# A change to a kernel

A Trainium2 kernel in raw Bass. Each change is traced through the code before it is run; then its result is given, and at the end why.

## The inputs

From the reference program:

~~~python
kernel_name = 'mk_seq_postln_d1_jaxref_r2_9bd3cb'
~~~

The reference program's inputs, by name, type and shape:

~~~text
L0_attn_x: float32 [4, 2048, 512]
L0_attn_band_importance: float32 [1, 1024]
L0_attn_Wq: float32 [512, 512]
L0_attn_bq: float32 [512]
L0_attn_Wk: float32 [512, 512]
L0_attn_bk: float32 [512]
L0_attn_Wv: float32 [512, 512]
L0_attn_bv: float32 [512]
L0_attn_Wo: float32 [512, 512]
L0_attn_bo: float32 [512]
L0_attn_gamma: float32 [512]
L0_attn_beta: float32 [512]
L0_ffn_weight: float32 [512, 512]
~~~

## The kernel

This version passes the check below. Parts that the changes do not touch are left out, as marked.

~~~python
from contextlib import ExitStack
import numpy as np
import concourse.bass as bass
from concourse import mybir
ALU = mybir.AluOpType
ACT = mybir.ActivationFunctionType
AX = mybir.AxisListType
F32 = mybir.dt.float32
F32R = mybir.dt.float32r
BF16 = mybir.dt.bfloat16
P = 128
NB, L, D = 4, 2048, 512
NH, HD = 16, 32
LBAND = 1024
TOPK = 3
HG = 4
NG = NH // HG
NS = NB * NG
IC = D // P
QB = 512
NQB = L // QB
NKC = L // P
UNITS = HG * (QB // P) * NQB
SCALE = 1.0 / float(np.sqrt(HD))
LN_EPS = 1e-5
MASKED = -2.0 ** 80
# ... lines 27 to 50 stand in the diff
def pair_steps(eng, step):
    step(0, 0, True, False)
    step(1, 1, True, True)
    with eng.Fori(0, (NPAIR - 2) // 2) as i:
        for par in range(2):
# ... lines 56 to 62 stand in the diff
            return ctx.enter_context(nc.sbuf_tensor(name, shape, dt))
# ... lines 64 to 74 stand in the diff
        wq = sb("wq", [P, IC, P])
        bias = sb("bias", [P, 3 * NG])
        hi = sb("hi", [P, 2, QB], F32R)
        lo = sb("lo", [P, 2, QB], F32R)
        umax = sb("umax", [P, UNITS // NQB, NQB])
        negm = sb("negm", [P, HG * NQB])
        msplit = sb("msplit", [P, 2 * HG * NQB])
        mhi = sb("mhi", [P, HG * NQB], F32R)
        mrow = sb("mrow", [2 * HG * NQB, P], F32R)
        ident = sb("ident", [P, P])
        identb = sb("identb", [P, P], BF16)
        ones = sb("ones", [P, P])
        hadm = sb("hadm", [P, P])
        ternT = sb("ternT", [P, IC, D], BF16)
        wscale = sb("wscale", [P, D])
        small = sb("small", [P, 64])
        band_buf = vst[0:1].rearrange("p a c d -> p (a c d)")[:, 0:2 * (LBAND + 8)].rearrange("p (a n) -> p a n", a=2)
        stats = sb("stats", [P, 2 * TPG, 6])
        mv = sb("mv", [P, 2 * TPG, 2])
        lnv = sb("lnv", [P, 2 * TPG, 4])
        qsc = sb("qsc", [P, TPG, 4])
        rows = prob[:].rearrange("p a b c -> p (a b) c")
# ... lines 97 to 99 left out
        tR = [[rows[:, 8 + 2 * i + t, :] for t in range(2)] for i in range(2)]
        tC = [hi[:, t, :].bitcast(F32) for t in range(2)]
# ... lines 102 to 115 stand in the diff
        band_row = rows[0:1, 8:10, :].rearrange("p a n -> p (a n)")
        band_all = band_buf[0:1, 0, :]
# ... lines 118 to 124 stand in the diff
        had_ld = sem("had_ld")
        bias_ld = sem("bias_ld")
        mask_ld = sem("mask_ld")
        wkv_ld = sem("wkv_ld")
# ... lines 129 to 135 stand in the diff
        c_st = sem("c_st")
        stk_ones = sem("stk_ones")
# ... lines 138 to 144 left out
        tern_c = sem("tern_c")
        kproj = sem("kproj")
        vproj = sem("vproj")
        qproj = sem("qproj")
        k_hi = sem("k_hi")
        k_lo = sem("k_lo")
        v_cp = sem("v_cp")
        q_hi = sem("q_hi")
        q_lo = sem("q_lo")
        msc = sem("msc")
        mred = sem("mred")
# ... lines 156 to 158 left out
        mcp = sem("mcp")
        sc = sem("sc")
        ex = sem("ex")
# ... lines 162 to 168 stand in the diff
        c_xb = sem("c_xb")
        c_xg = sem("c_xg")
# ... lines 171 to 187 left out
        k_stk = [sem("k_stk0"), sem("k_stk1")]
        xk_ld = [sem("xk_ld0"), sem("xk_ld1")]
        c_ldc = [sem(f"c_ldc{t}") for t in range(TPG)]
        c_ldx = [sem(f"c_ldx{t}") for t in range(TPG)]
# ... lines 192 to 249 stand in the diff
                        .then_inc(c_ldc[t], 16)
                def load_rows(k, t):
                    sp.dma_start(tX[t], x[bass.ds(b * L + k * (TPG * P) + t * P, P), :]).then_inc(c_ldx[t], 16)
# ... lines 253 to 260 left out
                def store(k, par, former=True):
                    if former:
                        sp.wait_ge(c_st, (b * NPAIR + k) * (TPG * 16))
                    for t in range(TPG):
                        sp.wait_ge(c_o, (b * NPAIR + k) * TPG + t + 1)
                        sp.dma_start(out[bass.ds(b * L + k * (TPG * P) + t * P, P), :], tA[par][t]).then_inc(c_st, 16)
# ... lines 267 to 280 left out
                wait_alone(sp, c_st, (b + 1) * (NPAIR * TPG * 16), passed)
            sp.dma_start(rows[0:1, 8:10, :], band.rearrange("a (b n) -> a b n", b=2)).then_inc(band_ld, 16)
            sp.dma_start(rows[:, 0:4, :], w_ffn.rearrange("(c p) n -> p c n", p=P)).then_inc(wf_ld, 16)
            load_w(wkv[:, 0], 1, 0).then_inc(wkv_ld, 16)
            load_w(wkv[:, 1], 2, 0).then_inc(wkv_ld, 16)
            load_w(wq[:], 0, 0).then_inc(wq_ld, 16)
            sp.dma_start(bias[:], bqkv).then_inc(bias_ld, 16)
            load_x(xk[:, 0], 0, 0).then_inc(xk_ld[0], 16)
            load_x(xk[:, 1], 0, 1).then_inc(xk_ld[1], 16)
            load_x(xq[:], 0, 0).then_inc(xq_ld, 16)
            sp.dma_start(hadm[:], had).then_inc(had_ld, 16)
            sp.sem_inc(cst, 16)
            sp.wait_ge(stk_ones, 4)
# ... lines 294 to 423 stand in the diff
                    def output_projection(t):
                        pe.wait_ge(c_ldc[t], (g + 1) * 16)
                        if tail:
                            pe.wait_ge(c_n1, g * TPG)
                        for h in range(NG):
                            mm = nc.tensor.matmul(ps_wo[t], tC[t][:, h * P:(h + 1) * P], wo_sb[:, h, :],
                                                  start=h == 0, stop=h == NG - 1)
                        mm.then_inc(c_wo, 1)
                    if head:
                        output_projection(0)
                    if tail:
                        for t in range(TPG):
                            pe.wait_ge(c_w, (g - 1) * TPG + t + 1)
                            for c in range(IC):
                                mm = nc.tensor.transpose(ps_t[t][:, c * P:(c + 1) * P], w[t][:, c * P:(c + 1) * P], ident[:])
                            mm.then_inc(c_wt, 1)
                            pe.wait_ge(c_wtc, (g - 1) * TPG + t + 1)
                            for c in range(IC):
                                mm = nc.tensor.matmul(ps_h[t][:, c * P:(c + 1) * P], a[t][:, c * P:(c + 1) * P], hadm[:],
                                                      start=True, stop=True)
                            mm.then_inc(c_h, 1)
                    if head:
                        output_projection(1)
                    if tail:
                        for t in range(TPG):
                            pe.wait_ge(c_q, (g - 1) * TPG + t + 1)
                            for c in range(IC):
                                mm = nc.tensor.transpose(ps_t[t].bitcast(BF16)[:, c * P:(c + 1) * P],
                                                         a[t].bitcast(BF16)[:, c * P:(c + 1) * P], identb[:])
                            mm.then_inc(c_qt, 1)
                        for t in range(TPG):
                            pe.wait_ge(c_qtc, (g - 1) * TPG + t + 1)
                            for c in range(IC):
                                mm = nc.tensor.matmul(ps_h[t], w[t].bitcast(BF16)[:, c * P:(c + 1) * P], ternT[:, c, :],
                                                      start=c == 0, stop=c == IC - 1)
                            mm.then_inc(c_ffn, 1)
                pair_steps(pe, step)
            pe.wait_ge(idf, 5)
# ... lines 462 to 531 stand in the diff
                    a, w = tA[1 - par], tW[1 - par]
                    former = (g - 1) * TPG
# ... lines 534 to 537 left out
                    if tail:
                        for t in range(TPG):
                            if not head:
                                act.wait_ge(c_st, (former - TPG) * 16)
                            act.wait_ge(c_wt, former + t + 1)
                            nc.scalar.activation(a[t], ps_t[t], ACT.Copy).then_inc(c_wtc, 1)
                        for t in range(TPG):
                            act.wait_ge(c_q1, former + t + 1)
                            act.wait_ge(c_h, former + t + 1)
                            nc.scalar.activation(a[t].bitcast(BF16)[:, 0:D], w[t], ACT.Copy, bias=-MAGIC).then_inc(c_q, 1)
                    if head:
                        roots(chain + 1, slice(0, TPG))
                    if tail:
                        for t in range(TPG):
                            act.wait_ge(c_qt, former + t + 1)
                            act.wait_ge(c_q, former + t + 1)
                            nc.scalar.activation(w[t].bitcast(BF16)[:, 0:D], ps_t[t].bitcast(BF16)[:, 0:D],
                                                 ACT.Copy).then_inc(c_qtc, 1)
                    roots(chain + 1 + head, slice(0 if head else TPG, 2 * TPG if tail else TPG))
                pair_steps(act, step)
            act.sem_inc(oz_cp, 1)
# ... lines 559 to 603 stand in the diff
                nc.vector.tensor_copy(mhi[:], negm[:]).then_inc(mstep, 1)
# ... lines 605 to 617 stand in the diff
                    g = b * NPAIR + k
# ... lines 619 to 622 left out
                    steps = [0]
                    def mark(ins):
                        steps[0] += 1
                        ins.then_inc(c_dve, 1)
                        return steps[0]
                    def own(k):
                        dve.wait_ge(c_dve, base + k)
                    def statistics(col, src):
                        k = mark(nc.vector.bn_stats(stats[:, col, :], src))
                        wait_alone(dve, c_dve, base + k, passed)
                        return mark(nc.vector.bn_aggr(mv[:, col, :], stats[:, col, :]))
                    def inverse_roots(last, number, cols):
                        own(last)
                        nc.vector.tensor_scalar(lnv[:, cols, 0], mv[:, cols, 1], LN_EPS, None, ALU.add).then_inc(c_ve, 1)
# ... lines 637 to 652 left out
                    if tail:
# ... lines 654 to 662 left out
                        for t in range(TPG):
                            own(mark(nc.vector.tensor_scalar(w0[t], ps_h[t], qsc[:, t, 2:3], 7.0, ALU.mult, ALU.min)))
                            nc.vector.tensor_scalar(w0[t], w0[t], -8.0, MAGIC, ALU.max, ALU.add).then_inc(c_q1, 1)
# ... lines 666 to 683 left out
                    if head:
                        for t in range(TPG):
                            normal(t, r[t]).then_inc(c_x1, 1)
                        for t in range(TPG):
                            dve.wait_ge(c_x1, g * TPG + t + 1)
                            a, s, half = r[t], tS[t], D // 2
# ... lines 690 to 707 left out
            nc.vector.tensor_reduce(band_s[:, 0:1], band_row, AX.X, ALU.max, negate=True).then_inc(band_mx, 1)
# ... lines 709 to 715 left out
            nc.vector.tensor_scalar(qmask[:, 0:LBAND], band_all2[:, 0:LBAND], FOUND, MASKED, ALU.is_equal, ALU.mult)\
                .then_inc(mask_ok, 1)
            dve.wait_ge(wf_ld, 16)
            step(nc.vector.tensor_reduce(small[:, 0:IC], wf, AX.X, ALU.add, apply_absolute_value=True))
            step(nc.vector.tensor_scalar(small[:, 0:IC], small[:, 0:IC], 1.0 / D, 1e-5, ALU.mult, ALU.max))
            step(nc.vector.tensor_scalar(small[:, 4:4 + IC], small[:, 0:IC], 0.5, None, ALU.mult))
            step(nc.vector.tensor_scalar(small[:, 8:8 + IC], small[:, 0:IC], -0.5, None, ALU.mult))
            dve.wait_ge(idf, 5)
            for oc in range(IC):
                step(nc.vector.tensor_scalar(neg, wf[:, oc], small[:, 8 + oc:9 + oc], None, ALU.is_lt))
                step(nc.vector.scalar_tensor_tensor(out=ternb[:, oc], in0=wf[:, oc], scalar=small[:, 4 + oc:5 + oc], in1=neg,
                                                    op0=ALU.is_gt, op1=ALU.subtract))
                ins = nc.vector.tensor_scalar(diag[:, oc * P:(oc + 1) * P], ident[:], small[:, oc:oc + 1], None, ALU.mult)
                if oc < IC - 1:
                    step(ins)
# ... lines 731 to 766 stand in the diff
                wait_alone(pool, c_par, (b + 1) * 64, passed)
                def add_bias(k, t, par):
                    pool.wait_ge(c_ldx[t], (b * NPAIR + k + 1) * 16)
                    nc.gpsimd.tensor_tensor(tR[par][t], tX[t], bob, ALU.add).then_inc(c_xb, 1)
                def add_beta(k, t):
                    pool.wait_ge(c_xb, (b * NPAIR + k) * TPG + t + 1)
                    nc.gpsimd.tensor_tensor(tS[t], tX[t], bet, ALU.add).then_inc(c_xg, 1)
                def step(k, par, more=True):
                    g = b * NPAIR + k
                    for t in range(TPG):
                        pool.wait_ge(c_n1, g * TPG + t + 1)
                        pool.wait_ge(c_xg, g * TPG + t + 1)
                        nc.gpsimd.tensor_tensor(tR[par][t], tR[par][t], gam, ALU.mult).then_inc(c_ng, 1)
# ... lines 780 to 791 left out
                with pool.Fori(0, (NPAIR - 2) // 2) as i:
# ... lines 793 to 801 left out
            pool.wait_ge(idf, 4)
# ... lines 803 to 821 stand in the diff
           L0_attn_Wo, L0_attn_bo, L0_attn_gamma, L0_attn_beta, L0_ffn_weight):
# ... lines 823 to 825 left out
    x = np.asarray(L0_attn_x).reshape(NB * L, D)
# ... lines 827 to 829 left out
    def interleave(a):
        return a.reshape(-1, NG, HG, HD).transpose(0, 1, 3, 2).reshape(a.shape)
    wq, wk, wv = (np.asarray(w).T for w in (L0_attn_Wq, L0_attn_Wk, L0_attn_Wv))
    bq, bk, bv = (np.asarray(v) for v in (L0_attn_bq, L0_attn_bk, L0_attn_bv))
    arrays = {
        "x": x,
        "xT": x.T,
# ... lines 837 to 852 left out
~~~

## The check

Each version is built for the chip and then run in the instruction-level simulator with its race detector on. The run must end, and the outputs must be finite and agree with the reference within bounds. A version can fail by a data race, a semaphore race, a deadlock, NaN or inf, wrong values, a read of memory that it has not written, or a refusal by the build. The simulator fills memory that was never written with NaN and refuses most reads of bytes that still belong to an earlier tile. The race detector takes semaphore waits and drains, with what follows from them, as order. Queue order serves between TensorE's matmuls and transposes, except in the row-tile case below; on another engine it does not order a compute instruction's write after an earlier compute instruction's read, whatever the distance. It also counts as data races, when nothing orders them, two engines on one PSUM bank and 32-partition quadrant, reads included; two matmuls from different row tiles of one tiling mode into one bank and quadrant; and two Pool instructions in which different Q7 cores both read or both write the same 16 partitions, the cores being counted from each operand's start partition. A wait on an engine's compute instruction covers its earlier compute instructions. Most reads of SBUF or PSUM bytes last written under another tensor's name are refused, padding included.

## Change 1, to the kernel above

~~~diff
--- before.py
+++ after.py
@@ -27,24 +27,32 @@
 MAGIC = 1.5 * 2.0 ** 23
 RMASK, RM0, RSTACK, RALL = 96, 97, 97, 99
 PAD, FOUND = -5.0, -7.0
-NPB = 4
+NPB = 6
 NSTK = 3 * 16
-POOL_CHUNKS = [0, 1, 2, 4, 5, 7, 8, 10, 11]
-NADD = len(POOL_CHUNKS) - 1
-ADD_OF = {c: max(i - 1, 0) for i, c in enumerate(POOL_CHUNKS)}
-PE_FIRST = next(c for c in range(NKC) if c not in POOL_CHUNKS)
-FIRST_UNITS = 1
+NBLK = NG * NQB
+NSB, NMB = 3, 3
+PE_SUMS = [2, 5, 8, 11, 14, 15]
+POOL_SUMS = [c for c in range(NKC) if c not in PE_SUMS]
+NADD = len(POOL_SUMS) - 1
+ADD_OF = {c: max(i - 1, 0) for i, c in enumerate(POOL_SUMS)}
+UNIT_CHUNKS = range(1, 14)
 TPG = 2
 NPAIR = L // P // TPG
 CHAINS = 2 * NPAIR + 1
 D_FIRST, D_BOTH, D_LAST = 28, 42, 19
 D_BATCH = D_FIRST + (NPAIR - 1) * D_BOTH + D_LAST
-def unit_steps():
-    places = [(c, i) for c in range(FIRST_UNITS, NKC - 1) for i in ((0, 1, 2, 2) if c in POOL_CHUNKS else (0, 1, 1, 2, 2, 3))]
-    steps = {}
+def unit_places():
+    places = {c: [[], [], [], []] for c in range(NKC)}
     for u in range(UNITS):
-        steps.setdefault(places[u * len(places) // UNITS], []).append(u)
-    return steps
+        c, k = divmod(u * 5 * len(UNIT_CHUNKS) // UNITS, 5)
+        places[UNIT_CHUNKS[c]][min(k, 3)].append(u)
+    return places
+def former_chunk(c):
+    if c >= NPB:
+        return c - NPB, False
+    return max(k for k in range(NKC) if k % NPB == c), True
+def block_of(eng, b, i):
+    return eng.Fori(b * NBLK + i, b * NBLK + i + 1)
 def wait_alone(eng, sem, value, passed):
     eng.wait_ge(sem, value)
     eng.sem_inc(passed, 1)
@@ -56,7 +64,7 @@
             step(i * 2 + (2 + par), par, True, True)
     step(NPAIR, 0, False, True)
 def build(nc, x, xT, wT, bqkv, woT, w_ffn, band, gamma, beta, bo, had, out):
-    units_at = unit_steps()
+    units_at = unit_places()
     ctxT = nc.dram_tensor("ctxT_dram", (NS, P, L), F32, kind="Internal").ap()
     with ExitStack() as ctx:
         def sb(name, shape, dt=F32):
@@ -64,11 +72,12 @@
         def sem(name):
             return ctx.enter_context(nc.semaphore(name))
         kst = [sb(f"kst{i}", [P, HG, L], F32R) for i in range(2)]
-        qcur = sb("qcur", [P, NQB, HG, QB], F32R)
-        qnew = sb("qnew", [P, HG, QB], F32R)
+        qst = [sb(f"qst{i}", [P, HG, QB], F32R) for i in range(2)]
         vst = sb("vst", [P, 2, NKC, P])
         prob = sb("prob", [P, NPB, HG, QB])
         acc = sb("acc", [P, HG, QB])
+        obuf = sb("obuf", [P, QB])
+        zinv = sb("zinv", [P, QB])
         xk = sb("xk", [P, 2, IC, QB])
         xq = sb("xq", [P, IC, QB])
         wkv = sb("wkv", [P, 2, IC, P])
@@ -102,14 +111,14 @@
         tX = [lo[:, t, :].bitcast(F32) for t in range(2)]
         wo_sb = vst[:, 1].rearrange("p c d -> p (c d)").rearrange("p (g n) -> p g n", g=IC)
         gam, bet, bob = acc[:, 0, :], acc[:, 1, :], acc[:, 2, :]
-        ps_s = ctx.enter_context(nc.psum_tensor("ps_s", [P, HG, QB], F32))
+        ps_s = ctx.enter_context(nc.psum_tensor("ps_s", [P, NSB, QB], F32))
         ps_o = ctx.enter_context(nc.psum_tensor("ps_o", [P, QB], F32))
         ps_z = ctx.enter_context(nc.psum_tensor("ps_z", [P, QB], F32))
-        ps_m = ctx.enter_context(nc.psum_tensor("ps_m", [P, 2, QB], F32))
+        ps_m = ctx.enter_context(nc.psum_tensor("ps_m", [P, NMB, QB], F32))
         ps_wo = [ps_s[:, t, :] for t in range(2)]
-        ps_h = [ps_s[:, 2 + t, :] for t in range(2)]
+        ps_h = [ps_s[:, 2, :], ps_m[:, 2, :]]
         ps_t = [ps_o[:, :], ps_z[:, :]]
-        zbuf, obuf = (prob[:, (NKC - 1) % NPB, h, :] for h in (2, 3))
+        ps_tern = [ps_s[:, 0, :], ps_s[:, 1, :], ps_s[:, 2, :], ps_m[:, 2, :]]
         wf = rows[:, 0:4, :]
         ternb = rows[:, 4:6, :].rearrange("p a n -> p (a n)").bitcast(BF16).rearrange("p (c n) -> p c n", c=IC)
         neg, diag = rows[:, 6, :], rows[:, 7, :]
@@ -118,7 +127,7 @@
         band_e, band_e_pad = band_all[:, 0:LBAND], band_all[:, LBAND:]
         band_all2 = band_buf[0:1, 1, :]
         band_s = small[0:1, 16:32]
-        qmask = qnew[0:1].rearrange("p h x -> p (h x)")
+        qmask = qst[0][0:1].rearrange("p h x -> p (h x)")
         passed = sem("passed")
         band_ld = sem("band_ld")
         wf_ld = sem("wf_ld")
@@ -129,7 +138,6 @@
         wq_ld = sem("wq_ld")
         xq_ld = sem("xq_ld")
         q_stk = sem("q_stk")
-        q_copy = sem("q_copy")
         q_cur = sem("q_cur")
         cst = sem("cst")
         c_par = sem("c_par")
@@ -162,7 +170,7 @@
         pv = sem("pv")
         padd = sem("padd")
         zdone = sem("zdone")
-        zinv = sem("zinv")
+        zrec = sem("zrec")
         oz_cp = sem("oz_cp")
         cnorm = sem("cnorm")
         cbias = sem("cbias")
@@ -192,58 +200,56 @@
         block = ctx.enter_context(nc.Block())
         @block.sync
         def _(sp):
-            def load_x(dst, stage, blk):
-                b = (stage >> 2) & (NB - 1)
-                return sp.dma_start(dst, xT.rearrange("(c p) t -> p c t", p=P)[:, :, bass.ds(b * L + blk * QB, QB)])
-            def load_w(dst, which, stage):
-                g = stage & (NG - 1)
-                return sp.dma_start(dst, wT[which].rearrange("(c p) n -> p c n", p=P)[:, :, bass.ds(g * P, P)])
+            def batch_of(b, blk):
+                return b if blk < NBLK else (b + 1) & (NB - 1)
+            def load_x(dst, batch, blk):
+                return sp.dma_start(dst, xT.rearrange("(c p) t -> p c t", p=P)[:, :, bass.ds(batch * L + blk * QB, QB)])
+            def load_w(dst, which, g):
+                return sp.dma_start(dst, wT[which].rearrange("(c p) n -> p c n", p=P)[:, :, g * P:(g + 1) * P])
             def stack(dst, parts, done):
                 for r, part in enumerate(parts):
                     sp.dma_start(dst[HD * r:HD * r + HD].bitcast(F32), part.bitcast(F32)).then_inc(done, 16)
-            def keys(stage, par):
+            def keys(stage, b, s):
+                par = s % 2
                 for t in range(NQB):
                     wait_alone(sp, vproj, stage * NQB + t + 1, passed)
                     if t < 2:
-                        load_x(xk[:, t], stage, t + 2).then_inc(xk_ld[t], 16)
+                        load_x(xk[:, t], batch_of(b, s * NQB), t + 2).then_inc(xk_ld[t], 16)
                     else:
-                        load_x(xk[:, t - 2], stage + 1, t - 2).then_inc(xk_ld[t - 2], 16)
+                        load_x(xk[:, t - 2], batch_of(b, (s + 1) * NQB), t - 2).then_inc(xk_ld[t - 2], 16)
                     sp.wait_ge(k_hi, stage * NQB + t + 1)
                     sp.wait_ge(k_lo, stage * NQB + t + 1)
                     stack(kst[par][:, :, t * QB:(t + 1) * QB], (hi[:, t % 2], lo[:, t % 2], hi[:, t % 2]),
                           k_stk[t % 2])
-                load_w(wkv[:, 0], 1, stage + 1).then_inc(wkv_ld, 16)
-                load_w(wkv[:, 1], 2, stage + 1).then_inc(wkv_ld, 16)
-            def queries(f):
+                load_w(wkv[:, 0], 1, (s + 1) % NG).then_inc(wkv_ld, 16)
+                load_w(wkv[:, 1], 2, (s + 1) % NG).then_inc(wkv_ld, 16)
+            def queries(f, b, k):
                 sp.wait_ge(q_hi, f + 1)
                 sp.wait_ge(q_lo, f + 1)
-                stack(qnew[:], (hi[:, 0], hi[:, 0], lo[:, 0]), q_stk)
-                load_x(xq[:], (f + 1) >> 2, (f + 1) & 3).then_inc(xq_ld, 16)
-                load_w(wq[:], 0, (f + 1) >> 2).then_inc(wq_ld, 16)
-            def copy(f, j):
-                sp.wait_ge(q_stk, (f + 1) * NSTK)
-                sp.dma_start(qcur[0:RMASK, bass.ds(j, 1)].rearrange("p a h x -> p (a h x)").bitcast(F32),
-                             qnew[0:RMASK].rearrange("p h x -> p (h x)").bitcast(F32)).then_inc(q_copy, 16)
-                wait_alone(sp, q_copy, (f + 1) * 16, passed)
-            def maxima(f, j):
+                stack(qst[k % 2], (hi[:, 0], hi[:, 0], lo[:, 0]), q_stk)
+                load_x(xq[:], batch_of(b, k + 1), (k + 1) % NQB).then_inc(xq_ld, 16)
+                load_w(wq[:], 0, (k + 1) // NQB % NG).then_inc(wq_ld, 16)
+            def maxima(f, k):
                 sp.wait_ge(mcp, f + 1)
                 for r in range(2):
-                    row = qcur[RM0 + r:RM0 + r + 1, bass.ds(j, 1)].rearrange("p a h x -> p (a h x)")
+                    row = qst[k % 2][RM0 + r:RM0 + r + 1].rearrange("p h x -> p (h x)")
                     sp.dma_start(row.bitcast(F32), mrow[HG * NQB * r:HG * NQB * (r + 1), :].bitcast(F32)).then_inc(q_cur, 16)
-            def store_context(n, stage, j):
+            def store_context(n, i, stage):
                 wait_alone(sp, cbias, n + 1, passed)
-                sp.dma_start(ctxT[bass.ds(stage, 1), :, bass.ds(j * QB, QB)].rearrange("s p l -> p (s l)"), obuf)\
+                j = i % NQB
+                sp.dma_start(ctxT[bass.ds(stage, 1), :, j * QB:(j + 1) * QB].rearrange("s p l -> p (s l)"), obuf[:])\
                     .then_inc(cst, 16)
             def tokens(b):
-                wait_alone(sp, pv, (b + 1) * (NG * NQB * NKC), passed)
-                sp.wait_ge(cst, (b + 1) * (NG * NQB * 16) + 16)
+                wait_alone(sp, pv, (b + 1) * (NBLK * NKC) + NKC, passed)
+                sp.wait_ge(zdone, (b + 1) * NBLK + 1)
+                sp.wait_ge(cst, (b + 1) * (NBLK * 16) + 16)
                 sp.dma_start(wo_sb, woT.rearrange("(g p) n -> p g n", p=P)).then_inc(c_par, 16)
                 sp.dma_start(gam, gamma.partition_broadcast(P)).then_inc(c_par, 16)
                 sp.dma_start(bet, beta.partition_broadcast(P)).then_inc(c_par, 16)
                 sp.dma_start(bob, bo.partition_broadcast(P)).then_inc(c_par, 16)
                 for t in range(2):
                     sp.wait_ge(k_stk[t], (b * NG + NG + 1) * (2 * NSTK))
-                sp.wait_ge(q_stk, (b * (NG * NQB) + NG * NQB + NQB + 1) * NSTK)
+                sp.wait_ge(q_stk, (b * NBLK + NBLK + 2) * NSTK)
                 def load_context(k, t):
                     sp.dma_start(tC[t].rearrange("p (g n) -> p g n", g=NG),
                                  ctxT.rearrange("s p l -> p s l")[:, bass.ds(b * NG, NG), bass.ds(k * (TPG * P) + t * P, P)])\
@@ -294,130 +300,118 @@
             sp.wait_ge(mask_ok, 2)
             for par in range(2):
                 for h in range(HG):
-                    sp.dma_start(kst[par][RMASK:RMASK + 1, h].bitcast(F32),
-                                 qnew[0:1].rearrange("p h x -> p (h x)").bitcast(F32)).then_inc(mask_ld, 16)
+                    sp.dma_start(kst[par][RMASK:RMASK + 1, h].bitcast(F32), qmask.bitcast(F32)).then_inc(mask_ld, 16)
             sp.wait_ge(mask_ld, 2 * HG * 16)
-            keys(0, 0)
-            queries(0)
-            with sp.Fori(0, NQB) as j:
-                copy(j, j)
-                queries(j + 1)
-                maxima(j, j)
+            keys(0, 0, 0)
+            queries(0, 0, 0)
+            maxima(0, 0)
+            queries(1, 0, 1)
             with sp.Fori(0, NB) as b:
-                with sp.Fori(0, NG // 2) as half:
-                    for par in range(2):
-                        stage = b * NG + half * 2 + par
-                        keys(stage + 1, 1 - par)
-                        with sp.Fori(0, NQB) as j:
-                            n = stage * NQB + j
-                            wait_alone(sp, sc, (n + 1) * (2 * NKC), passed)
-                            copy(n + NQB, j)
-                            queries(n + (NQB + 1))
-                            maxima(n + NQB, j)
-                            store_context(n, stage, j)
+                for i in range(NBLK):
+                    with block_of(sp, b, i) as n:
+                        s = i // NQB
+                        if i % NQB == 0:
+                            keys((n >> 2) + 1, (n >> 4) & (NB - 1), s + 1)
+                        maxima(n + 1, i + 1)
+                        wait_alone(sp, sc, (n + 1) * (HG * NKC), passed)
+                        queries(n + 2, (n >> 4) & (NB - 1), i + 2)
+                        store_context(n, i, (n >> 2) & (NS - 1))
                 tokens(b)
             sp.wait_ge(c_st, NS * NQB * 16)
             sp.wait_ge(wkv_ld, (NS + 2) * 32)
-            sp.wait_ge(wq_ld, ((NS + 1) * NQB + 2) * 16)
-            sp.wait_ge(xq_ld, ((NS + 1) * NQB + 2) * 16)
-            sp.wait_ge(q_cur, (NS + 1) * NQB * 32)
+            sp.wait_ge(wq_ld, (NS * NQB + 3) * 16)
+            sp.wait_ge(xq_ld, (NS * NQB + 3) * 16)
+            sp.wait_ge(q_cur, (NS * NQB + 1) * 32)
             for t in range(2):
                 sp.wait_ge(xk_ld[t], (NS + 1) * 32 + 16)
         @block.tensor
         def _(pe):
-            def keys(stage, par, first=False):
+            def keys(stage, n=None):
                 pe.wait_ge(wkv_ld, (stage + 1) * 32)
                 for t in range(NQB):
                     pe.wait_ge(xk_ld[t % 2], stage * 32 + (t // 2 + 1) * 16)
                     if t > 0:
                         pe.wait_ge(k_lo, stage * NQB + t)
-                    elif not first:
-                        pe.wait_ge(q_lo, stage * NQB + 1)
+                    elif n is not None:
+                        pe.wait_ge(q_lo, n + 2)
                     for c in range(IC):
                         mm = nc.tensor.matmul(ps_m[:, 0, :], wkv[:, 0, c], xk[:, t % 2, c], start=c == 0, stop=c == IC - 1)
                     mm.then_inc(kproj, 1)
                     if t > 0:
                         pe.wait_ge(v_cp, stage * NQB + t)
-                    elif not first:
-                        pe.wait_ge(mcp, stage * NQB)
+                    elif n is not None:
+                        pe.wait_ge(mcp, n + 1)
                     for u in range(QB // P):
                         for c in range(IC):
                             mm = nc.tensor.matmul(ps_m[:, 1, u * P:(u + 1) * P], xk[:, t % 2, c, u * P:(u + 1) * P],
                                                   wkv[:, 1, c], start=c == 0, stop=c == IC - 1)
                     mm.then_inc(vproj, 1)
-            def queries(f, first=False):
+                pe.wait_ge(k_lo, (stage + 1) * NQB)
+                pe.wait_ge(v_cp, (stage + 1) * NQB)
+            def queries(f):
                 pe.wait_ge(wq_ld, (f + 1) * 16)
                 pe.wait_ge(xq_ld, (f + 1) * 16)
-                if first:
-                    pe.wait_ge(k_lo, NQB)
-                else:
-                    pe.wait_ge(mred, f * UNITS)
                 for c in range(IC):
                     mm = nc.tensor.matmul(ps_m[:, 0, :], wq[:, c], xq[:, c], start=c == 0, stop=c == IC - 1)
                 mm.then_inc(qproj, 1)
-            def unit(u, f, stage, par, first=False):
+            def unit(u, f, k, stage=None):
                 if u == 0:
                     pe.wait_ge(q_stk, (f + 1) * NSTK)
-                    for t in range(2):
-                        pe.wait_ge(k_stk[t], (stage + 1) * (2 * NSTK))
-                    pe.wait_ge(v_cp, (stage + 1) * NQB)
-                elif u == 1 and not first:
-                    pe.wait_ge(mcp, f)
-                elif u >= 2:
-                    pe.wait_ge(mred, f * UNITS + u - 1)
+                    if stage is not None:
+                        for t in range(2):
+                            pe.wait_ge(k_stk[t], (stage + 1) * (2 * NSTK))
+                elif u >= NMB:
+                    pe.wait_ge(mred, f * UNITS + u - NMB + 1)
                 m, kb = divmod(u, NQB)
                 h, qt = divmod(m, QB // P)
-                nc.tensor.matmul(ps_m[:, u % 2, :], qnew[0:RSTACK, h, qt * P:(qt + 1) * P],
-                                 kst[par][0:RSTACK, h, kb * QB:(kb + 1) * QB], start=True, stop=True).then_inc(msc, 1)
+                nc.tensor.matmul(ps_m[:, u % NMB, :], qst[k % 2][0:RSTACK, h, qt * P:(qt + 1) * P],
+                                 kst[k // NQB % 2][0:RSTACK, h, kb * QB:(kb + 1) * QB], start=True, stop=True).then_inc(msc, 1)
             def maxima_to_rows(f, first=False):
                 if not first:
                     pe.wait_ge(q_cur, f * 32)
                 pe.wait_ge(mneg, f + 1)
                 nc.tensor.transpose(ps_m[0:2 * HG * NQB, 1, 0:P], msplit[:], ident[:]).then_inc(mtr, 1)
-            def scores(c, p, par, j):
-                for h in (2 * p, 2 * p + 1):
-                    mm = nc.tensor.matmul(ps_s[:, h, :], kst[par][0:RALL, h, c * P:(c + 1) * P],
-                                          qcur[0:RALL, bass.ds(j, 1), h, :].rearrange("p a x -> p (a x)"),
-                                          start=True, stop=True)
-                mm.then_inc(sc, 1)
+            def score(n, i, c, h, head=False):
+                if c == 0 and h == 0:
+                    pe.wait_ge(q_cur, (n + 1) * 32)
+                if not head or h >= NSB:
+                    pe.wait_ge(ex, n * (HG * NKC) + (HG * c + h - NSB + 1))
+                nc.tensor.matmul(ps_s[:, (i * HG * NKC + HG * c + h) % NSB, :], kst[i // NQB % 2][0:RALL, h, c * P:(c + 1) * P],
+                                 qst[i % 2][0:RALL, h, :], start=True, stop=True).then_inc(sc, 1)
             def column_sums(src, first, last):
                 for h in range(HG):
                     mm = nc.tensor.matmul(ps_z[HD * h:HD * h + HD, :], ones[:, 0:HD], src[:, h, :], start=first, stop=last)
                 return mm
-            def attend(n, f, stage, par, j):
-                pe.wait_ge(q_copy, (n + 1) * 16)
-                pe.wait_ge(q_cur, (n + 1) * 32)
-                scores(0, 0, par, j)
-                scores(0, 1, par, j)
+            def attend(n, i):
                 for c in range(NKC):
-                    if c == NKC - 1:
-                        queries(f + 1)
-                    for p in range(2):
-                        pe.wait_ge(ex, n * (2 * NKC) + 2 * c + p + 1)
+                    for h in range(HG):
                         if c < NKC - 1:
-                            scores(c + 1, p, par, j)
-                        for u in units_at.get((c, p), ()):
-                            unit(u, f, stage + 1, 1 - par)
+                            score(n, i, c + 1, h)
+                        elif i < NBLK - 1:
+                            score(n + 1, i + 1, 0, h)
+                        for u in units_at[c][h]:
+                            unit(u, n + 1, i + 1, (n >> 2) + 1 if i % NQB == NQB - 1 else None)
+                    if c == NKC - 2:
+                        maxima_to_rows(n + 1)
+                        queries(n + 2)
                     if c == 0:
-                        pe.wait_ge(oz_cp, n * 2 + 1)
+                        pe.wait_ge(oz_cp, n + 1)
+                    pe.wait_ge(ex, n * (HG * NKC) + HG * c + HG)
                     for h in range(HG):
-                        mm = nc.tensor.matmul(ps_o[HD * h:HD * h + HD, :], vst[:, par, c, HD * h:HD * h + HD],
+                        mm = nc.tensor.matmul(ps_o[HD * h:HD * h + HD, :], vst[:, i // NQB % 2, c, HD * h:HD * h + HD],
                                               prob[:, c % NPB, h, :], start=c == 0, stop=c == NKC - 1)
-                    if c in POOL_CHUNKS:
-                        mm.then_inc(pv, 1)
-                    for u in units_at.get((c, 2), ()):
-                        unit(u, f, stage + 1, 1 - par)
-                    if c not in POOL_CHUNKS:
-                        column_sums(prob[:, c % NPB], c == PE_FIRST, False).then_inc(pv, 1)
-                    for u in units_at.get((c, 3), ()):
-                        unit(u, f, stage + 1, 1 - par)
-                maxima_to_rows(f)
-                pe.wait_ge(padd, (n + 1) * NADD)
+                    if c in PE_SUMS:
+                        if c == PE_SUMS[0]:
+                            pe.wait_ge(zrec, n + 1)
+                        mm = column_sums(prob[:, c % NPB], c == PE_SUMS[0], False)
+                    mm.then_inc(pv, 1)
+                pe.wait_ge(padd, n * NADD + 2 * NADD)
                 column_sums(acc, False, True).then_inc(zdone, 1)
             def tokens(b):
                 pe.wait_ge(c_par, (b + 1) * 64)
-                pe.wait_ge(oz_cp, (b + 1) * (2 * NG * NQB) + 1)
-                wait_alone(pe, mcp, (b + 1) * (NG * NQB) + NQB, passed)
+                pe.wait_ge(oz_cp, (b + 1) * NBLK + 1)
+                pe.wait_ge(zrec, (b + 1) * NBLK + 1)
+                wait_alone(pe, mcp, (b + 1) * NBLK + 1, passed)
                 def step(k, par, head, tail):
                     g = b * NPAIR + k
                     a, w = tA[1 - par], tW[1 - par]
@@ -462,70 +456,78 @@
             pe.wait_ge(tern_ok, 1)
             for c in range(IC):
                 for oc in range(IC):
-                    nc.tensor.transpose(ps_s[:, c, :].bitcast(BF16)[:, oc * P:(oc + 1) * P],
+                    nc.tensor.transpose(ps_tern[c].bitcast(BF16)[:, oc * P:(oc + 1) * P],
                                         ternb[:, oc, c * P:(c + 1) * P], identb[:])
             for oc in range(IC):
                 mm = nc.tensor.matmul(ps_o[:, oc * P:(oc + 1) * P], ones[:], diag[:, oc * P:(oc + 1) * P], start=True, stop=True)
             mm.then_inc(tern_t, 1)
             pe.wait_ge(mask_ld, 2 * HG * 16)
             pe.wait_ge(tern_c, 5)
-            keys(0, 0, first=True)
-            queries(0, first=True)
-            with pe.Fori(0, NQB) as j:
-                for u in range(UNITS):
-                    unit(u, j, 0, 0, first=True)
-                queries(j + 1)
-                maxima_to_rows(j, first=True)
-                wait_alone(pe, q_cur, (j + 1) * 32, passed)
+            pe.sem_inc(pv, NKC)
+            pe.sem_inc(zdone, 1)
+            keys(0)
+            queries(0)
+            for u in range(UNITS):
+                unit(u, 0, 0, 0)
+            maxima_to_rows(0, first=True)
+            queries(1)
             with pe.Fori(0, NB) as b:
-                with pe.Fori(0, NG // 2) as half:
-                    for par in range(2):
-                        stage = b * NG + half * 2 + par
-                        keys(stage + 1, 1 - par)
-                        with pe.Fori(0, NQB) as j:
-                            n = stage * NQB + j
-                            attend(n, n + NQB, stage, par, j)
+                for i in range(NBLK):
+                    with block_of(pe, b, i) as n:
+                        if i == 0:
+                            for h in range(HG):
+                                score(n, 0, 0, h, head=True)
+                        if i % NQB == 0:
+                            keys((n >> 2) + 1, n)
+                        attend(n, i)
                 tokens(b)
                 wait_alone(pe, c_st, (b + 1) * (NPAIR * TPG * 16), passed)
         @block.scalar
         def _(act):
-            def bias_of(which, stage):
-                return bias[:, bass.ds((stage & (NG - 1)) + which * NG, 1)]
-            def keys(stage, par, first=False):
+            def bias_of(which, s):
+                g = s % NG
+                return bias[:, which * NG + g:which * NG + g + 1]
+            def keys(stage, s, n=None):
                 for t in range(NQB):
-                    if t == 0 and not first:
-                        act.wait_ge(q_stk, (stage * NQB + 1) * NSTK)
+                    if t == 0 and n is not None:
+                        act.wait_ge(q_stk, (n + 2) * NSTK)
                     if t >= 2:
                         act.wait_ge(k_stk[t % 2], stage * (2 * NSTK) + NSTK)
-                    wait_alone(act, kproj, stage * NQB + t + 1, passed)
-                    nc.scalar.activation(hi[:, t % 2], ps_m[:, 0, :], ACT.Identity, bias=bias_of(1, stage)).then_inc(k_hi, 1)
+                    act.wait_ge(kproj, stage * NQB + t + 1)
+                    nc.scalar.activation(hi[:, t % 2], ps_m[:, 0, :], ACT.Identity, bias=bias_of(1, s)).then_inc(k_hi, 1)
                     act.wait_ge(vproj, stage * NQB + t + 1)
-                    nc.scalar.activation(vst[:, par, t * (QB // P):(t + 1) * (QB // P), :].rearrange("p c d -> p (c d)"),
+                    nc.scalar.activation(vst[:, s % 2, t * (QB // P):(t + 1) * (QB // P), :].rearrange("p c d -> p (c d)"),
                                          ps_m[:, 1, :], ACT.Copy).then_inc(v_cp, 1)
-            def queries(f):
-                wait_alone(act, qproj, f + 1, passed)
-                nc.scalar.activation(hi[:, 0], ps_m[:, 0, :], ACT.Identity, bias=bias_of(0, f >> 2)).then_inc(q_hi, 1)
+            def queries(f, k):
+                act.wait_ge(qproj, f + 1)
+                nc.scalar.activation(hi[:, 0], ps_m[:, 0, :], ACT.Identity, bias=bias_of(0, k // NQB)).then_inc(q_hi, 1)
             def maxima_rows(f):
                 act.wait_ge(mtr, f + 1)
                 nc.scalar.activation(mrow[:], ps_m[0:2 * HG * NQB, 1, 0:P], ACT.Copy).then_inc(mcp, 1)
-            def attend(n, f):
-                for c in range(NKC):
-                    for p in range(2):
-                        act.wait_ge(sc, n * (2 * NKC) + 2 * c + p + 1)
-                        if c >= NPB and p == 0:
-                            act.wait_ge(pv, n * NKC + c - NPB + 1)
-                            if c - NPB in POOL_CHUNKS:
-                                act.wait_ge(padd, n * NADD + ADD_OF[c - NPB] + 1)
-                        if c == (NKC - 1) % NPB and p == 1:
-                            act.wait_ge(cst, (n + 1) * 16)
-                        nc.scalar.activation(prob[:, c % NPB, 2 * p:2 * p + 2, :], ps_s[:, 2 * p:2 * p + 2, :],
-                                             ACT.Exp, scale=SCALE).then_inc(ex, 1)
-                queries(f + 1)
-                act.wait_ge(pv, (n + 1) * NKC)
-                nc.scalar.activation(obuf, ps_o[:], ACT.Copy).then_inc(oz_cp, 1)
-                maxima_rows(f)
-                act.wait_ge(zdone, n + 1)
-                nc.scalar.activation(zbuf, ps_z[:], ACT.Copy).then_inc(oz_cp, 1)
+            def exponential(n, i, c, h):
+                act.wait_ge(sc, n * (HG * NKC) + HG * c + h + 1)
+                if h == 0:
+                    k, before = former_chunk(c)
+                    act.wait_ge(pv, n * NKC + k + 1 + (0 if before else NKC))
+                    if k in POOL_SUMS:
+                        act.wait_ge(padd, n * NADD + ADD_OF[k] + 1 + (0 if before else NADD))
+                nc.scalar.activation(prob[:, c % NPB, h, :], ps_s[:, (i * HG * NKC + HG * c + h) % NSB, :],
+                                     ACT.Exp, scale=SCALE).then_inc(ex, 1)
+            def attend(n, i, stage):
+                for c in range(1, NKC):
+                    for h in range(HG):
+                        exponential(n, i, c, h)
+                        if c == NKC - 1 and h == 1:
+                            maxima_rows(n + 1)
+                if i % NQB == 0:
+                    act.wait_ge(k_stk[0], (stage + 2) * (2 * NSTK))
+                queries(n + 2, i + 2)
+                if i < NBLK - 1:
+                    for h in range(HG):
+                        exponential(n + 1, i + 1, 0, h)
+                act.wait_ge(pv, n * NKC + 2 * NKC)
+                act.wait_ge(cst, (n + 1) * 16)
+                nc.scalar.activation(obuf[:], ps_o[:], ACT.Copy).then_inc(oz_cp, 1)
             def tokens(b):
                 def step(k, par, head, tail):
                     g = b * NPAIR + k
@@ -559,45 +561,46 @@
             act.wait_ge(band_mx, 1)
             nc.scalar.activation(band_e, band_row, ACT.Exp, bias=band_s[:, 0:1], accum_out=band_s[:, 1:2]).then_inc(band_ex, 1)
             act.wait_ge(bias_ld, 16)
-            keys(0, 0, first=True)
+            keys(0, 0)
             act.wait_ge(k_stk[0], 2 * NSTK)
-            queries(0)
-            with act.Fori(0, NQB) as j:
-                queries(j + 1)
-                maxima_rows(j)
+            queries(0, 0)
+            maxima_rows(0)
+            queries(1, 1)
             with act.Fori(0, NB) as b:
-                with act.Fori(0, NG // 2) as half:
-                    for par in range(2):
-                        stage = b * NG + half * 2 + par
-                        keys(stage + 1, 1 - par)
-                        with act.Fori(0, NQB) as j:
-                            n = stage * NQB + j
-                            attend(n, n + NQB)
+                for i in range(NBLK):
+                    with block_of(act, b, i) as n:
+                        if i == 0:
+                            for h in range(HG):
+                                exponential(n, 0, 0, h)
+                        if i % NQB == 0:
+                            keys((n >> 2) + 1, i // NQB + 1, n)
+                        attend(n, i, n >> 2)
                 tokens(b)
                 wait_alone(act, c_st, (b + 1) * (NPAIR * TPG * 16), passed)
         @block.vector
         def _(dve):
-            def bias_of(which, stage):
-                return bias[:, bass.ds((stage & (NG - 1)) + which * NG, 1)]
-            def low_part(dst, high, which, stage):
-                return nc.vector.scalar_tensor_tensor(out=dst, in0=ps_m[:, 0, :], scalar=bias_of(which, stage),
+            def bias_of(which, s):
+                g = s % NG
+                return bias[:, which * NG + g:which * NG + g + 1]
+            def low_part(dst, high, which, s):
+                return nc.vector.scalar_tensor_tensor(out=dst, in0=ps_m[:, 0, :], scalar=bias_of(which, s),
                                                       in1=high.bitcast(F32), op0=ALU.add, op1=ALU.subtract)
-            def keys(stage, first=False):
+            def keys(stage, s, n=None):
                 for t in range(NQB):
-                    if t == 0 and not first:
-                        dve.wait_ge(q_stk, (stage * NQB + 1) * NSTK)
+                    if t == 0 and n is not None:
+                        dve.wait_ge(q_stk, (n + 2) * NSTK)
                     dve.wait_ge(k_hi, stage * NQB + t + 1)
                     if t >= 2:
                         dve.wait_ge(k_stk[t % 2], stage * (2 * NSTK) + NSTK)
-                    low_part(lo[:, t % 2], hi[:, t % 2], 1, stage).then_inc(k_lo, 1)
-            def queries(f):
+                    low_part(lo[:, t % 2], hi[:, t % 2], 1, s).then_inc(k_lo, 1)
+            def queries(f, k):
                 dve.wait_ge(q_hi, f + 1)
-                low_part(lo[:, 0], hi[:, 0], 0, f >> 2).then_inc(q_lo, 1)
+                low_part(lo[:, 0], hi[:, 0], 0, k // NQB).then_inc(q_lo, 1)
             def maxima(f):
                 for u in range(UNITS):
                     dve.wait_ge(msc, f * UNITS + u + 1)
                     m, kb = divmod(u, NQB)
-                    nc.vector.tensor_reduce(umax[:, m, kb:kb + 1], ps_m[:, u % 2, :], AX.X, ALU.max).then_inc(mred, 1)
+                    nc.vector.tensor_reduce(umax[:, m, kb:kb + 1], ps_m[:, u % NMB, :], AX.X, ALU.max).then_inc(mred, 1)
                 dve.wait_ge(mred, (f + 1) * UNITS)
                 nc.vector.tensor_reduce(negm[:], umax[:], AX.X, ALU.max, negate=True).then_inc(mstep, 1)
                 dve.wait_ge(mstep, f * 2 + 1)
@@ -605,13 +608,10 @@
                 dve.wait_ge(mstep, f * 2 + 2)
                 nc.vector.tensor_copy(msplit[:, 0:HG * NQB], mhi[:].bitcast(F32))
                 nc.vector.tensor_tensor(msplit[:, HG * NQB:], negm[:], mhi[:].bitcast(F32), ALU.subtract).then_inc(mneg, 1)
-            def normalise(n, stage):
-                dve.wait_ge(oz_cp, n * 2 + 3)
-                nc.vector.reciprocal(zbuf, zbuf).then_inc(zinv, 1)
-                dve.wait_ge(zinv, n + 1)
-                nc.vector.tensor_tensor(obuf, obuf, zbuf, ALU.mult).then_inc(cnorm, 1)
-                dve.wait_ge(cnorm, n + 1)
-                nc.vector.tensor_scalar(obuf, obuf, bias_of(2, stage), None, ALU.add).then_inc(cbias, 1)
+            def inverse_sums(n):
+                dve.wait_ge(cbias, n + 1)
+                dve.wait_ge(zdone, n + 2)
+                nc.vector.reciprocal(zinv[:], ps_z[:]).then_inc(zrec, 1)
             def tokens(b):
                 wait_alone(dve, c_par, (b + 1) * 64, passed)
                 def step(k, par, head, tail):
@@ -731,36 +731,42 @@
             ins.then_inc(tern_ok, 1)
             dve.wait_ge(tern_t, 1)
             for c in range(IC):
-                nc.vector.tensor_copy(ternT[:, c, :], ps_s[:, c, :].bitcast(BF16)[:, 0:D]).then_inc(tern_c, 1)
+                nc.vector.tensor_copy(ternT[:, c, :], ps_tern[c].bitcast(BF16)[:, 0:D]).then_inc(tern_c, 1)
             nc.vector.tensor_copy(wscale[:], ps_o[:]).then_inc(tern_c, 1)
             dve.wait_ge(bias_ld, 16)
-            keys(0, first=True)
-            queries(0)
-            with dve.Fori(0, NQB) as j:
-                maxima(j)
-                queries(j + 1)
+            dve.sem_inc(zrec, 1)
+            keys(0, 0)
+            queries(0, 0)
+            maxima(0)
+            queries(1, 1)
             with dve.Fori(0, NB) as b:
-                with dve.Fori(0, NG // 2) as half:
-                    for par in range(2):
-                        stage = b * NG + half * 2 + par
-                        keys(stage + 1)
-                        with dve.Fori(0, NQB) as j:
-                            n = stage * NQB + j
-                            maxima(n + NQB)
-                            queries(n + (NQB + 1))
-                            normalise(n, stage)
+                for i in range(NBLK):
+                    with block_of(dve, b, i) as n:
+                        if i % NQB == 0:
+                            keys((n >> 2) + 1, i // NQB + 1, n)
+                        maxima(n + 1)
+                        queries(n + 2, i + 2)
+                        inverse_sums(n)
                 tokens(b)
                 wait_alone(dve, c_st, (b + 1) * (NPAIR * TPG * 16), passed)
         @block.gpsimd
         def _(pool):
+            def normalise(n, i):
+                pool.wait_ge(oz_cp, n + 2)
+                pool.wait_ge(zrec, n + 2)
+                nc.gpsimd.tensor_tensor(obuf[:], obuf[:], zinv[:], ALU.mult).then_inc(cnorm, 1)
+                wait_alone(pool, cnorm, n + 1, passed)
+                g = 2 * NG + i // NQB
+                nc.gpsimd.tensor_scalar(obuf[:], obuf[:], 1.0, bias[:, g:g + 1], ALU.mult, ALU.add).then_inc(cbias, 1)
             def attend(n):
-                for i in range(NADD):
-                    c = POOL_CHUNKS[i + 1]
-                    pool.wait_ge(ex, n * (2 * NKC) + 2 * c + 2)
-                    if i == 0:
-                        a = prob[:, POOL_CHUNKS[0] % NPB]
+                for k in range(NADD):
+                    c = POOL_SUMS[k + 1]
+                    pool.wait_ge(ex, n * (HG * NKC) + HG * c + HG)
+                    if k == 0:
+                        pool.wait_ge(zdone, n + 1)
+                        a = prob[:, POOL_SUMS[0] % NPB]
                     else:
-                        pool.wait_ge(padd, n * NADD + i)
+                        pool.wait_ge(padd, n * NADD + NADD + k)
                         a = acc[:]
                     nc.gpsimd.tensor_tensor(acc[:], a, prob[:, c % NPB], ALU.add).then_inc(padd, 1)
             def tokens(b):
@@ -803,19 +809,24 @@
             nc.gpsimd.tensor_copy(identb[:], ident[:]).then_inc(idf, 1)
             pool.wait_ge(idf, 5)
             nc.gpsimd.memset(qmask[:, LBAND:].bitcast(F32), 0.0).then_inc(mask_ok, 1)
-            nc.gpsimd.memset(qcur[RMASK:RALL].bitcast(F32), 1.0).then_inc(stk_ones, 1)
-            pool.wait_ge(stk_ones, 1)
-            nc.gpsimd.memset(qnew[RMASK:RSTACK].bitcast(F32), 1.0).then_inc(stk_ones, 1)
+            for i in range(2):
+                if i > 0:
+                    pool.wait_ge(stk_ones, i)
+                nc.gpsimd.memset(qst[i][RMASK:RALL].bitcast(F32), 1.0).then_inc(stk_ones, 1)
             for i in range(2):
                 pool.wait_ge(stk_ones, 2 + i)
                 nc.gpsimd.memset(kst[i][RMASK:RALL].bitcast(F32), 1.0).then_inc(stk_ones, 1)
             pool.wait_ge(stk_ones, 4)
             pool.wait_ge(mask_ok, 2)
+            pool.sem_inc(padd, NADD)
             with pool.Fori(0, NB) as b:
-                with pool.Fori(0, NG) as g:
-                    stage = b * NG + g
-                    with pool.Fori(0, NQB) as j:
-                        attend(stage * NQB + j)
+                for i in range(NBLK):
+                    with block_of(pool, b, i) as n:
+                        if i > 0:
+                            normalise(n - 1, i - 1)
+                        attend(n)
+                        if i == NBLK - 1:
+                            normalise(n, i)
                 tokens(b)
                 wait_alone(pool, c_st, (b + 1) * (NPAIR * TPG * 16), passed)
 def kernel(L0_attn_x, L0_attn_band_importance, L0_attn_Wq, L0_attn_bq, L0_attn_Wk, L0_attn_bk, L0_attn_Wv, L0_attn_bv,
~~~

### Trace

1. The hunks in order.
 - Constants: `NPB` 4 to 6, three-bank `NSB`, `NMB`, new `PE_SUMS`/`POOL_SUMS`, `unit_places`, `former_chunk`, `block_of`.
 - SBUF: `qcur`/`qnew` give way to `qst[0..1]`; `obuf` and `zinv` become tensors.
 - PSUM: `ps_s` 3 banks, `ps_m` 3 banks, `ps_h`/`ps_tern` re-aimed. `qmask` now views `qst[0]`.
 - Semaphores: `q_copy` goes; the semaphore `zinv` is renamed `zrec`.
 - SP: the copy step goes, `maxima`, `queries`, `tokens` get new counts.
 - PE: one `sc` per head, units for block n+1, `pv` and `zdone` pre-incremented.
 - ACT: one Exp per head, the `ps_z` copy goes.
 - DVE: `normalise` becomes `inverse_sums`, `zrec` pre-incremented.
 - Pool: `normalise` moves here, `padd` pre-incremented, memsets of `qst`.

2. Space. PSUM: 3 + 1 + 1 + 3 = 8 banks of 2 KiB, exactly the eight there are. SBUF per partition: `qcur` 32 KiB and `qnew` 8 KiB leave; `qst` 16, `prob` +16, `obuf` 2 and `zinv` 2 arrive. The net is -4 KiB, so no growth.

3. Is the `prob` ring ordered? Block n+1 chunk 0 reuses slot 0, last held by `former_chunk(0)` = 12. ACT waits `pv` at `(n+1)*16 + 13`. PE starts with `pv` = 16 and adds 16 a block, so chunk 12 of block n gives 16 + 16n + 13, the same number. For `padd`, `POOL_SUMS` = [0,1,3,4,6,7,9,10,12,13], `NADD` = 9; chunk 12 has `ADD_OF` 7, so the wait is `(n+1)*9 + 8`, and the eighth add of block n brings 9 + 9n + 8. Equal again. A middle chunk: c = 6 of block n follows chunk 0, `pv` at `16n + 1 + 16`, which matches 16 + 16n + 1.

4. Are the score banks safe? Within a batch, score G = 64n + 4c + h takes the banks in turn mod 3 and, after the batch's first three scores, waits `ex` at G - 2, hence Exp number G - 3 done. At c = 15, h = 0 of the next block: 64(n+1) - 2 = 64n + 62, which is the Exp of chunk 15, head 1, two before the end. ACT places `maxima_rows(n + 1)` after exactly that Exp; PE's `maxima_to_rows` was issued at c = 14 and does not need it. No cycle there.

5. Bank use in `ps_m`. The last unit u = 63 uses bank 0, u = 61 bank 1, u = 62 bank 2. `maxima_to_rows` waits `mneg`, which follows all 64 reductions. Unit 1 of the next block writes bank 1, read by ACT's `mrow` copy, with no wait of its own. Unit 0 waits `q_stk` at (f+1)*48, and SP issues that stack only after `maxima` has waited `mcp`; the chain covers bank 1.

6. `qst`. SP's `queries(n + 2)` writes `qst[i % 2]` after `wait_alone(sp, sc, (n + 1) * (HG * NKC), passed)`, so block n's scores have read it. `maxima(n + 1)` writes rows 97 and 98 of the other tensor, whose scores of block n-1 were awaited in the preceding trip. Rows 96 to 98 are memset before use.

7. `hi[:, 0]` in ACT `queries(n + 2)`: is the stack of f = n+1 finished? `qproj` of n+2 comes after unit 0 on PE, which waited `q_stk` at (n+2)*48. Covered; with `i % NQB == 0` the extra `k_stk[0]` wait handles the key stacks.

8. The end of a block, now split over PE, DVE, ACT and Pool. The lines:
 - PE: `column_sums(acc, False, True).then_inc(zdone, 1)`, `zdone` starts at 1, so block n ends at n+2.
 - DVE: `dve.wait_ge(cbias, n + 1)`, `dve.wait_ge(zdone, n + 2)`, then the reciprocal into `zinv` with `.then_inc(zrec, 1)`. `dve.sem_inc(zrec, 1)` comes first, so `inverse_sums(n)` brings `zrec` from n+1 to n+2.
 - Pool: `normalise(n, i)` waits `oz_cp` n+2 and `zrec` n+2, multiplies `obuf` by `zinv`, then the bias step increments `cbias`.

9. Does the `cbias` wait belong to the earlier block? Its evident use is to keep `zinv` until Pool has read it, which for block n needs normalise(n-1), count n. The code asks n+1. Run n = 0: DVE needs `cbias` >= 1. That first printed increment is in `normalise(0, 0)`, called by Pool in block i = 1, after `pool.wait_ge(zrec, n + 2)` = 2. `zrec` is 1 from the pre-increment, and the second increment sits behind DVE's wait for `cbias` >= 1. Each waits for the other.

10. Could something else raise either count? `zrec` is a new name, with increments only at `dve.sem_inc(zrec, 1)` and the reciprocal. The added pre-increments cover `pv`, `zdone`, `zrec` and `padd`, none for `cbias`. Some setup lines are left out, but an unseen extra `cbias` of 1 would have let the old `store_context(n)`, which also waits `cbias` n+1, store before the old bias step on the same block; the passing version rules that out. The new `store_context` keeps n+1, which is right for a store and consistent with a start at 0.

11. What stops? Pool reaches its block 1 after finishing `attend(0)`: that needs `zdone` >= 1, given, and Exps of block 0. So Pool arrives at `normalise(0)` and sits on `zrec`. DVE sits in `inverse_sums(0)`. SP sits on `cbias` 1 in `store_context(0)`. PE, in block 1, stops at `pe.wait_ge(zrec, n + 1)` = 2 at chunk 2, if not sooner. Nothing outside the ring can release it.

12. Other places, briefly: Pool `tensor_scalar` and `tensor_tensor` operate on SBUF only, so the rule against GpSimd in PSUM, stated in the Trainium skill on PSUM, is kept. ACT's `obuf` write waits `cst` at (n+1)*16, initial 16 plus stores up to n-1, correct. DVE reading `ps_z` comes after `zdone`.

13. Weighing: the ring, bank and stack counts close, whereas the `cbias`/`zrec` cycle is met in the first block on every schedule and needs no special timing. No race found precedes it. The forecast is that the run stops with DVE and Pool waiting on each other.

Verdict before the run: it deadlocks (chance of passing: 2 in 100).

### Result

The version deadlocked.

~~~text
DeadlockException: Deadlock detected!
simulate(): machine quiescent with 8 timeline(s) still parked — deadlock:
  Core 0: DVE waits for PL, PL waits for DVE.
  The program has branches, so an instruction said to be still to come may never run.
  Core 0: DVE is stuck at I-20011 (EventSemaphore, just before kernel.py:614): cbias (Sem145) is 0 and must be >= 1. PL I-25495 (TensorScalarPtr, kernel.py:760) would add 1, but comes 2 instructions after I-25492, where PL is stuck; 15 more instructions would add to it.
  Core 0: PL is stuck at I-25492 (TensorTensor, kernel.py:757): zrec (Sem142) is 1 and must be >= 2. DVE I-20012 (Reciprocal, kernel.py:614) would add 1, but comes 1 instruction after I-20011, where DVE is stuck; 15 more instructions would add to it.
  Core 0: ACT is stuck at I-13707 (RegisterAlu, just before kernel.py:514): sc (Sem137) is 76 and must be >= 77. PE I-1896 (Matmult, kernel.py:379) adds 1 on each pass of its loop, and PE is stuck in that loop at I-2729; 1023 more instructions would add to it.
  Core 0: PE is stuck at I-2729 (Matmult, kernel.py:367): mred (Sem132) is 128 and must be >= 129. DVE I-19738 (TensorReduce, kernel.py:603) adds 1 on each pass of its loop, and DVE is stuck in that loop at I-20011; 1023 more instructions would add to it.
  Core 0: SP is stuck at I-226 (EventSemaphore, just before kernel.py:240): cbias (Sem145) is 0 and must be >= 1. PL I-25495 (TensorScalarPtr, kernel.py:760) would add 1, but comes 2 instr
~~~

## Trying a fix

Step 9 found it: DVE's `cbias` 0 of 1 and Pool's `zrec` 1 of 2 are that cycle, set off by the added `cbias` wait. The repair can ask for `normalise(n - 1)`, count n. `store_context` rightly keeps n+1. The message is cut in SP's line.

~~~diff
--- before.py
+++ after.py
@@ -610,5 +610,5 @@
                 nc.vector.tensor_tensor(msplit[:, HG * NQB:], negm[:], mhi[:].bitcast(F32), ALU.subtract).then_inc(mneg, 1)
             def inverse_sums(n):
-                dve.wait_ge(cbias, n + 1)
+                dve.wait_ge(cbias, n)
                 dve.wait_ge(zdone, n + 2)
                 nc.vector.reciprocal(zinv[:], ps_z[:]).then_inc(zrec, 1)
~~~

Block 0 now passes at count 0, so `zrec` reaches 2 and frees Pool. Afterwards count n still places the reciprocal behind `normalise(n - 1)`, the last reader of `zinv`; the increment to n+1 needs this reciprocal's `zrec`, so the wait races with nothing. No space changes. The token phase and later blocks have not run yet, and views on left-out lines could hide a second fault, but the printed counts close across the batch boundary. Chance of passing: 83 in 100.

The patched version passed the check.

The run confirms that count n on DVE ends the ring, and that the printed counts close through all four batches; the patched version was not run on a chip. The patch cures the fault. It gives up no part of the change and no printed overlap: the reciprocal still waits for Pool's last read of `zinv`. The other printed `cbias` wait, in `store_context`, needed no mending.

## Why change 1 failed

The rule is that a wait must be able to reach its count by increments that do not themselves depend on that wait, directly or through another engine. It comes from the printed code. Engines meet only through semaphores, by the Trainium skill's architecture page, so a chip would hang too. In the old kernel DVE did the whole normalisation, and its `normalise` did not wait on `cbias`.

The trace in hindsight. The forecast of a deadlock was right. Steps 8 and 9 decided it, setting `cbias` n+1 against the `zrec` count at n = 0. Step 10 had to reason about left-out setup lines; the message settles it with `cbias` at 0. Step 11's "if not sooner" fits: PE stops in chunk 1 at unit 3 of f = 2, as 128 + 3 - 3 + 1 = 129, with `sc` at 64 + 12 = 76.

To carry over. When a step moves to another engine and its old order becomes a pair of semaphore waits, run block 0 with each semaphore's starting value. A wait meant for the preceding block needs that block's count or a head start; with a head start, every other wait on that semaphore must shift with it.
